# A change to a kernel

A Trainium2 kernel in raw Bass. Each change is traced through the code before it is run; then its result is given, and at the end why.

## The inputs

From the reference program:

~~~python
kernel_name = 'mk_adaln_ffn_d1_seqx_r8_59e4d1'
~~~

The reference program's inputs, by name, type and shape:

~~~text
x: float32 [16, 128, 256]
cond_2048: float32 [16, 256]
L0_cond_ada_w: float32 [256, 1536]
L0_cond_ada_b: float32 [1536]
L0_cond_qkv_w: float32 [256, 6144]
L0_cond_qkv_b: float32 [6144]
L0_cond_out_w: float32 [2048, 256]
L0_cond_out_b: float32 [256]
L0_cond_ffn_w1: float32 [256, 1024]
L0_cond_ffn_b1: float32 [1024]
L0_cond_ffn_w2: float32 [1024, 256]
L0_cond_ffn_b2: float32 [256]
L0_ffn_attn_norm_w: float32 [256]
L0_ffn_q_w: float32 [2048, 256]
L0_ffn_k_w: float32 [512, 256]
L0_ffn_v_w: float32 [512, 256]
L0_ffn_o_w: float32 [256, 2048]
L0_ffn_q_norm_w: float32 [128]
L0_ffn_k_norm_w: float32 [128]
L0_ffn_ffn_norm_w: float32 [256]
L0_ffn_gate_w: float32 [8, 256]
L0_ffn_wg: float32 [8, 176, 256]
L0_ffn_wu: float32 [8, 176, 256]
L0_ffn_wd: float32 [8, 256, 176]
~~~

## The kernel

This version passes the check below. Parts that the changes do not touch are left out, as marked.

~~~python
import concourse.bass as bass
from concourse import mybir
from contextlib import ExitStack
F32 = mybir.dt.float32
F32R = mybir.dt.float32r
BF16 = mybir.dt.bfloat16
I32 = mybir.dt.int32
U32 = mybir.dt.uint32
ALU = mybir.AluOpType
ACT = mybir.ActivationFunctionType
X = mybir.AxisListType.X
B, T, D = 16, 128, 256
P = 128
KD = D // P
GB = 4
NG = B // GB
GT = GB * T
H, DH = 16, 128
# ... lines 19 to 22 left out
E, I = 8, 176
IC = I // 2
CH = 8
BA = 12
BC = (BA, B - BA)
TC = tuple((n * T * 2 - 1) // P + E for n in BC)
# ... lines 29 to 34 stand in the diff
def program(nc, ins, out):
    ctx = ExitStack()
    with ctx:
        place = {}
        cursor = [16512]
        def sb(name, shape, dtype=F32, at=None):
            size = 2 if dtype is BF16 else 4
            for n in shape[1:]:
                size *= n
            size = -(-size // 32) * 32
            if at is None:
                at = cursor[0]
                cursor[0] += size
            place[name] = (at, at + size)
            return nc.alloc_sbuf_tensor_at(name, shape, dtype, offset=at)
        def sem(name):
            return ctx.enter_context(nc.semaphore(name))
        xres = sb("xres", [P, B, D])
# ... lines 53 to 55 left out
        gate = sb("gate", [P, GB, D])
        xn = sb("xn", [P, GB, D], at=place["gate"][0])
        obias = sb("obias", [P, D])
        ident = sb("ident", [P, P])
# ... lines 60 to 74 left out
        W = cursor[0]
# ... lines 76 to 116 left out
        W2 = W + 112 * KB
# ... lines 118 to 145 left out
        probs = sb("probs", [P, GB, E], at=W2 + 47 * KB)
        early = place["act_t"][0]
        w3_hi = [sb("w3_hi0", [P, E, 2 * I], F32R, at=W), sb("w3_hi1", [P, E, 2 * I], F32R, at=W + 64 * KB)]
        w3_lo = [sb("w3_lo0", [P, E, 2 * I], F32R, at=W + 11 * KB), sb("w3_lo1", [P, E, 2 * I], F32R, at=early + 4 * KB)]
        w3_raw = [sb("w3_raw0", [P, E, 2 * I], at=W + 11 * KB), sb("w3_raw1", [P, E, 2 * I], at=early + 4 * KB)]
        wd_hi = sb("wd_hi", [IC, E, 2, D], F32R, at=W + 32 * KB)
        wd_lo = sb("wd_lo", [IC, E, 2, D], F32R, at=W + 48 * KB)
# ... lines 153 to 160 stand in the diff
        iota_i = sb("iota_i", [P, 32], I32, at=W + 27 * KB)
        iota = sb("iota", [P, 32], at=W + 27 * KB + 128)
        before = sb("before", [P, E, E], at=W + 27 * KB + 256)
        rw = sb("rw", [P, KD, E], at=W + 27 * KB + 512)
# ... lines 165 to 170 left out
        count = sb("count", [P, 3, E], at=W + 30 * KB + 800)
        slot = sb("slot", [P, BA, E], at=W + 31 * KB)
        two = sb("two", [P, 2, BA], at=W + 31 * KB + 384)
        index = sb("index", [P, 2, B], U32, at=W + 31 * KB + 480)
        weight = sb("weight", [P, 2, B], at=W + 31 * KB + 608)
        tile_f = sb("tile_f", [P, 32], at=W + 31 * KB + 736)
        tile_e = sb("tile_e", [P, NT], I32, at=W + 27 * KB + 768)
        e_base = sb("e_base", [P, E], at=W + 30 * KB + 896)
# ... lines 179 to 181 left out
        base_i = sb("base_i", [P, 32], I32, at=W + 26 * KB)
        above = sb("above", [P, E, BA], at=place["gt"][0])
        prefix = sb("prefix", [P, E, E], at=place["eq"][0])
        match = sb("match", [P, 2, BA, E], at=place["gt"][0])
# ... lines 186 to 208 stand in the diff
        d_ada1, d_ada2 = sem("d_ada1"), sem("d_ada2")
        d_ring = [sem(f"d_ring{c}") for c in range(H // 2)]
        PAIR = 48
        d_scratch = sem("d_scratch")
        d_gate = sem("d_gate")
        d_wq, d_wkv, d_oproj, d_rope = sem("d_wq"), sem("d_wkv"), sem("d_oproj"), sem("d_rope")
        d_w3 = [sem(f"d_w3{k}") for k in range(KD)]
# ... lines 216 to 223 stand in the diff
        w_lo1p = sem("w_lo1p")
        def lo1(c, i):
            return (w_lo1p, 3 * c + i + 1) if c < 2 else (w_lo1, 3 * (c - 2) + i + 1)
# ... lines 227 to 233 stand in the diff
        a_q, a_k, a_v, a_mx, a_ex, a_ri, a_pn, a_pt, a_oh, a_ol = (
            sem(f"a_{x}") for x in ("q", "k", "v", "mx", "ex", "ri", "pn", "pt", "oh", "ol"))
        r_gb, r_b, r_mul, r_x = sem("r_gb"), sem("r_b"), sem("r_mul"), sem("r_x")
        f_up, f_dp, f_g, f_h, f_l = (sem(f"f_{x}") for x in ("up", "dp", "g", "h", "l"))
        w_ohi3, w_olo3 = sem("w_ohi3"), sem("w_olo3")
        w_hi3, w_lo3, g_tab = sem("w_hi3"), sem("w_lo3"), sem("g_tab")
        g_kp, g_vp, g_qp, g_tp, g_qtp, g_op, g_pvp, g_ktp, g_sp = (
            sem(f"g_{x}") for x in ("kp", "vp", "qp", "tp", "qtp", "op", "pvp", "ktp", "sp"))
        g_ex, g_ksq, g_sq, g_ph, g_vh, g_qt, g_oh, g_kt = (
            sem(f"g_{x}") for x in ("ex", "ksq", "sq", "ph", "vh", "qt", "oh", "kt"))
        g_x, g_mx, g_nb, g_kb, g_qb, g_ks, g_kr, g_pl, g_ss, g_ri, g_vl, g_ol = (
            sem(f"g_{x}") for x in ("x", "mx", "nb", "kb", "qb", "ks", "kr", "pl", "ss", "ri", "vl", "ol"))
        g_ka, g_rk, g_kv, g_qr, g_rq, g_qv, g_pn = (
            sem(f"g_{x}") for x in ("ka", "rk", "kv", "qr", "rq", "qv", "pn"))
        w_hi4, w_lo4 = sem("w_hi4"), sem("w_lo4")
        e_xp, e_xh, e_xl, e_gu, e_sg, e_h, e_hp, e_hh, e_hl, e_dp, e_o = (
            sem(f"e_{x}") for x in ("xp", "xh", "xl", "gu", "sg", "h", "hp", "hh", "hl", "dp", "o"))
# ... lines 251 to 262 stand in the diff
                self.n, self.g, self.kind, self.part = n, g, kind, part
        def background_norm(g, h, first):
            if first and 3 <= h < 3 + 4 * (NG - 1):
                return NormJob(1 + (h - 3) // 4, 1 + (h - 3) // 4, 0, (h - 3) % 4)
# ... lines 267 to 308 left out
        def _(sp):
# ... lines 310 to 312 left out
            def load_pair(c):
                hs, cs = slice(2 * c, 2 * c + 2), slice(2 * DH * c, 2 * DH * (c + 1))
                sp.dma_start(wqk_raw[:, hs], ins["wqk"][:, hs]).then_inc(d_ring[c], 16)
                sp.dma_start(wv_raw[:, :, cs], ins["wv"][:, :, cs]).then_inc(d_ring[c], 16)
                sp.dma_start(wo_raw[:, hs], ins["wo"][:, hs]).then_inc(d_ring[c], 16)
            load_x(0)
            sp.dma_start(cond_t[:], ins["cond_t"]).then_inc(d_first, 16)
            sp.dma_start(ada_bt[:], ins["ada_bt"]).then_inc(d_first, 16)
            sp.dma_start(bqkv[:], ins["bqkv"]).then_inc(d_first, 16)
            sp.dma_start(ada_w[:, :, 0:2 * D], ins["ada_w"][:, :, 0:2 * D]).then_inc(d_ada1, 16)
            load_pair(0)
            load_pair(1)
            sp.dma_start(ada_w[:, :, 2 * D:], ins["ada_w"][:, :, 2 * D:]).then_inc(d_ada2, 16)
# ... lines 326 to 335 left out
            sp.dma_start(gates_dram, gates[:]).then_inc(d_scratch, 16)
            sp.wait_ge(d_scratch, 16)
            sp.wait_ge(n_tp, 2 * NG)
            sp.dma_start(gate[:], gates_dram[0:GB, 0, :].partition_broadcast(P)).then_inc(d_gate, 16)
            for g in range(1, NG):
                sp.wait_ge(n_tp, 2 * (NG + g))
                sp.dma_start(gate[:], gates_dram[bass.ds(g * GB, GB), 0, :].partition_broadcast(P)).then_inc(d_gate, 16)
            sp.wait_ge(a_kp, 3 * H + 8)
            sp.dma_start(w1_raw[:], ins["w1"]).then_inc(d_w1, 16)
            sp.dma_start(w2_raw[:], ins["w2"]).then_inc(d_w2, 16)
            sp.wait_ge(a_vp, NG * H)
            sp.dma_start(wkv_raw[:], ins["wkv"]).then_inc(d_wkv, 16)
            sp.dma_start(wq_raw[:], ins["wq"]).then_inc(d_wq, 16)
            sp.wait_ge(a_op, NG * H)
            sp.dma_start(wo2_raw[:], ins["wo2"]).then_inc(d_oproj, 16)
            sp.dma_start(rope[:], ins["qk_norm"].partition_broadcast(P)).then_inc(d_rope, 16)
            sp.dma_start(cos_sin[:], ins["cos_sin"]).then_inc(d_rope, 16)
# ... lines 353 to 355 left out
            sp.dma_start(gate[:], gates_dram[0:GB, 1, :].partition_broadcast(P)).then_inc(d_gate, 16)
            for g in range(1, NG):
                sp.wait_ge(n_tp, 2 * (2 * NG + g))
                sp.dma_start(gate[:], gates_dram[bass.ds(g * GB, GB), 1, :].partition_broadcast(P)).then_inc(d_gate, 16)
            sp.wait_ge(f_up, NG * NF)
            sp.wait_ge(f_dp, NG * NF)
# ... lines 362 to 380 stand in the diff
                    sp.wait_ge(g_ss, NG * 4 * GB)
                    sp.wait_ge(g_ktp, B)
                    sp.wait_ge(s_v, S_LIST)
                    sp.wait_ge(d_send[0], 16 * 2 * BC[0])
                if i == TC[0]:
# ... lines 386 to 415 stand in the diff
            nc.gpsimd.memset(neg_half[:], -0.5).then_inc(consts, 1)
            nc.gpsimd.memset(ident[:], 0.0).then_inc(consts, 1)
            nc.gpsimd.memset(eps[:], EPS).then_inc(consts, 1)
            pool.wait_ge(consts, 3)
            nc.gpsimd.affine_select(out=ident[:], in_=ident[:], compare_op=ALU.not_equal, fill=1.0, base=0,
                                    pattern=[[-1, P]], channel_multiplier=1).then_inc(consts, 1)
            def norm(n, rms=False):
                pool.wait_ge(n_st, n + 1)
                nc.gpsimd.tensor_tensor(vare[:], mv[:, :, 1], eps[:, 0:GB], ALU.add).then_inc(n_ve, 1)
                if rms:
                    nc.gpsimd.tensor_tensor(mean2[:], mv[:, :, 0], mv[:, :, 0], ALU.mult).then_inc(n_m2, 1)
                    pool.wait_ge(n_m2, 2 * (n - 2 * NG) + 1)
                    pool.wait_ge(n_ve, n + 1)
                    nc.gpsimd.tensor_tensor(vare[:], vare[:], mean2[:], ALU.add).then_inc(n_m2, 1)
                    pool.wait_ge(n_m2, 2 * (n - 2 * NG) + 2)
# ... lines 431 to 437 left out
            def residual_bias(r, g, gb):
                pool.wait_ge(d_gate, 16 * (r + 1))
                for b in range(GB):
                    nc.gpsimd.tensor_tensor(gb[:], gate[:, b], obias[:], ALU.mult).then_inc(r_gb, 1)
                    xs = xres[:, bass.ds(g * GB + b, 1), :].rearrange("p a d -> p (a d)")
                    pool.wait_ge(r_gb, GB * r + b + 1)
                    nc.gpsimd.tensor_tensor(xs, xs, gb[:], ALU.add).then_inc(r_b, 1)
                    if b < GB - 1:
                        pool.wait_ge(r_b, GB * r + b + 1)
            def normalise(n, h):
                pool.wait_ge(a_ri, n + 1)
                nc.gpsimd.tensor_tensor(p1[:, h % 2], p1[:, h % 2],
                                        rinv[:, h % 2].unsqueeze(2).broadcast_to([P, GB, T]),
                                        ALU.mult).then_inc(a_pn, 1)
# ... lines 452 to 470 left out
            nc.gpsimd.memset(mask_f[:], 0.0).then_inc(consts, 1)
            pool.wait_ge(consts, 5)
            nc.gpsimd.affine_select(out=mask_f[:], in_=mask_f[:], compare_op=ALU.is_ge, fill=-1e30, base=0,
                                    pattern=[[-1, T]], channel_multiplier=1).then_inc(consts, 1)
# ... lines 475 to 479 left out
            def send(r, j):
                b, k = j // 2, j % 2
                c = r // (NG - 1)
                if j == 0:
                    if r == 0:
                        pool.wait_ge(d_scratch, 48)
# ... lines 486 to 505 stand in the diff
                    pool.wait_ge(g_kb, s.seq + 1)
                    nc.gpsimd.tensor_tensor(kr[:], kr[:], kb[:], ALU.add).then_inc(g_ka, 1)
                if s.new():
                    pool.wait_ge(g_qb, n + 1)
                    nc.gpsimd.tensor_tensor(qr[:, s.u % 2], qr[:, s.u % 2], rb[:], ALU.add).then_inc(g_qr, 1)
                if s.live(3):
                    pool.wait_ge(g_ri, n - 2)
                    nc.gpsimd.tensor_tensor(p2[:, (s.u - 3) % 2], p2[:, (s.u - 3) % 2],
                                            rinv[:, (s.u - 3) % 2].unsqueeze(2).broadcast_to([P, REP, T]),
                                            ALU.mult).then_inc(g_pn, 1)
                if s.new():
# ... lines 517 to 519 left out
                    nc.gpsimd.tensor_tensor(q_ve[:, s.u % 2], q_ms[:, s.u % 2], eps[:, 0:REP], ALU.add).then_inc(g_qv, 1)
# ... lines 521 to 524 left out
                if new_seq:
# ... lines 526 to 528 left out
                    nc.gpsimd.tensor_tensor(k_ve[:], k_ms[:], eps[:, 0:HKV], ALU.add).then_inc(g_kv, 1)
# ... lines 530 to 535 left out
                if s.g == NG - 1 and W31_STEP <= s.u < W31_STEP + 4:
                    for t in (2 * (s.u - W31_STEP), 2 * (s.u - W31_STEP) + 1):
                        pool.wait_ge(w_hi4, E + t + 1)
                        nc.gpsimd.tensor_tensor(w3_lo[1][:, t], w3_raw[1][:, t], w3_hi[1][:, t].bitcast(F32),
                                                ALU.subtract).then_inc(w_lo4p, 1)
                if s.g >= 2 and 1 <= s.u <= 8:
                    send(s.g - 2, s.u - 1)
                if s.u == 4 * GB:
                    for j in range(3):
                        send(NG - 2, j)
                if s.u == 4 * GB + 1:
                    for j in range(3, 6):
                        send(NG - 2, j)
# ... lines 549 to 562 stand in the diff
                    pool.wait_ge(g_x, B)
                if g == NG - 1:
                    pool.wait_ge(n_xn, 4 * NG)
                xg = xres[:, g * GB:(g + 1) * GB]
# ... lines 567 to 586 stand in the diff
                nc.scalar.activation(probs[:], probs[:], ACT.Exp).then_inc(t_ex, 1)
            def cur(c, g):
                for k in range(KD):
                    nc.scalar.activation(cur_hi[:, k], act_t[:, k, bass.ds(g * GT, GT)], ACT.Copy).then_inc(c_hi, 1)
            def split_pair(c):
                hs, cs = slice(2 * c, 2 * c + 2), slice(2 * DH * c, 2 * DH * (c + 1))
                act.wait_ge(d_ring[c], PAIR)
                if c == 4:
                    act.wait_ge(ada_p, 2)
                    act.wait_ge(ada_s, 9)
                    act.wait_ge(d_scratch, 16)
# ... lines 598 to 600 left out
            act.wait_ge(d_first, 48)
# ... lines 602 to 651 left out
            def split3(c):
                act.wait_ge(d_wkv, 16)
                nc.scalar.activation(wkv_hi[:, :, bass.ds(c * 256, 256)], wkv_raw[:, :, bass.ds(c * 256, 256)],
                                     ACT.Copy).then_inc(w_hi3, 1)
                act.wait_ge(d_wq, 16)
                nc.scalar.activation(wq_hi[:, :, bass.ds(c * 512, 512)], wq_raw[:, :, bass.ds(c * 512, 512)],
                                     ACT.Copy).then_inc(w_hi3, 1)
            def split_out(c):
                act.wait_ge(d_oproj, 16)
# ... lines 661 to 705 left out
            def step(s):
# ... lines 707 to 739 left out
                if s.live(5):
                    act.wait_ge(g_pvp, n - 4)
                    if s.had(6):
                        act.wait_ge(g_op, n - 5)
# ... lines 744 to 777 left out
                if late_chunk(s.u):
                    act.wait_ge(d_wd, 16)
# ... lines 780 to 785 left out
            def gate_silu(i):
# ... lines 787 to 789 left out
                nc.scalar.activation(sg[:, i % 2], bank[1 + i % 2][:, 0:I], ACT.Silu).then_inc(e_sg, 1)
# ... lines 791 to 795 left out
            def expert_out(i):
                act.wait_ge(e_dp, i + 1)
                if i >= NO:
                    act.wait_ge(d_eo[i % NO], 16 * (i // NO))
                nc.scalar.activation(eo[:, i % NO], bank[4 + i % 2][:, 0:D], ACT.Copy).then_inc(e_o, 1)
# ... lines 801 to 817 left out
        def _(dve):
# ... lines 819 to 832 left out
            def norm_apply_rms(n, g):
                dve.wait_ge(n_rs, n + 1)
                for b in range(GB):
                    last = nc.vector.tensor_scalar(xn[:, b], xres[:, bass.ds(g * GB + b, 1), :].rearrange("p a d -> p (a d)"),
                                                   rstd[:, b:b + 1], None, ALU.mult)
                last.then_inc(n_xn, 1)
            def norm_rows(n, g):
                dve.wait_ge(n_rs, n + 1)
# ... lines 841 to 847 stand in the diff
                dve.wait_ge(n_tp, 2 * n + k + 1)
                nc.vector.tensor_copy(h_t[:, k], src[:]).then_inc(n_ev, 1)
            def norm_weight(n, g, k, kind, src):
                dve.wait_ge(n_tp, 2 * n + k + 1)
                nc.vector.tensor_scalar(span(act_t, k, g), src[:], norm_w[:, kind, k:k + 1], None,
                                        ALU.mult).then_inc(n_ev, 1)
            def norm_ada(n, g, k, kind, src):
# ... lines 855 to 860 left out
            def routing_part(r, part, src=None):
                p = probs[:]
                wide = [P, GB, E]
                if part == 0:
                    lg = src[:, 0:GB * E].rearrange("p (b e) -> p b e", b=GB)
                    dve.wait_ge(t_ltp, r + 1)
                    nc.vector.tensor_reduce(r4[:, 0], lg, X, ALU.max).then_inc(t_v0, 1)
                    dve.wait_ge(t_v0, 2 * r + 1)
                    nc.vector.tensor_tensor(p, lg, r4[:, 0].unsqueeze(2).broadcast_to(wide), ALU.subtract).then_inc(t_v0, 1)
                    return
                done = [(0, 4, 7)[part - 1]]
                def after():
                    dve.wait_ge(t_v, r * RV + done[0])
                def inc(i):
                    done[0] += 1
                    i.then_inc(t_v, 1)
# ... lines 877 to 897 left out
                if part == 3:
# ... lines 899 to 915 left out
                    nc.vector.tensor_tensor(comb[:, bass.ds(r * GB, GB), :], p, r4[:, 1].unsqueeze(2).broadcast_to(wide),
                                            ALU.mult).then_inc(t_cb, 1)
            def place_rows(r, part):
                sl, tw = slot[:, r * GB:(r + 1) * GB], two[:, :, r * GB:(r + 1) * GB]
                done = [GS * r + part]
                def after():
                    dve.wait_ge(s_v, done[0])
                def inc(i):
                    done[0] += 1
                    i.then_inc(s_v, 1)
                if part == 0:
                    dve.wait_ge(s_rank, r + 1)
                    inc(nc.vector.tensor_tensor(sl, bank[2][:, 0:GB * E].rearrange("p (b e) -> p b e", e=E),
                                                e_base[:].unsqueeze(1).broadcast_to([P, GB, E]), ALU.add))
                    return
                after()
                inc(nc.vector.tensor_tensor(sl, sl, picked[:, 0, 1:GB + 1], ALU.mult))
                after()
                nc.vector.tensor_reduce(tw[:, 1], sl, X, ALU.max)
                inc(nc.vector.tensor_reduce(tw[:, 0], sl, X, ALU.add))
# ... lines 936 to 941 stand in the diff
                inc(nc.vector.scalar_tensor_tensor(
                    out=above[:, :, 0:n], in0=total.unsqueeze(2).broadcast_to([P, E, n]), scalar=1.0 / P,
                    in1=iota[:, 0:n].unsqueeze(1).broadcast_to([P, E, n]), op0=ALU.mult, op1=ALU.is_gt))
                after()
                inc(nc.vector.tensor_reduce(count[:, 0], above[:, :, 0:n], X, ALU.add))
                after()
                inc(nc.vector.tensor_tensor(prefix[:], count[:, 0].unsqueeze(1).broadcast_to([P, E, E]), before[:],
                                            ALU.mult))
                after()
                inc(nc.vector.tensor_reduce(count[:, 1], prefix[:], X, ALU.add))
                after()
            def tile_experts(c, after, inc):
                tiles, t0 = TC[c], TC[0] * c
                inc(nc.vector.tensor_tensor(count[:, 2], count[:, 0], count[:, 1], ALU.add))
                after()
                inc(nc.vector.tensor_tensor(
# ... lines 958 to 966 stand in the diff
                    mt, sl.unsqueeze(1).broadcast_to([P, 2, n, E]), tw.unsqueeze(3).broadcast_to([P, 2, n, E]),
                    ALU.is_equal))
                after()
                inc(nc.vector.tensor_tensor(
                    mt, mt, comb[:, b0:b0 + n].unsqueeze(1).broadcast_to([P, 2, n, E]), ALU.mult))
                after()
                inc(nc.vector.tensor_reduce(weight[:, :, b0:b0 + n], mt, X, ALU.add))
            def first_tiles(part):
                done = [(3 * GS, S_LIST)[part]]
                def after():
                    dve.wait_ge(s_v, done[0])
                def inc(i):
                    done[0] += 1
                    i.then_inc(s_v, 1)
                after()
                if part == 0:
                    tiles = TC[0]
# ... lines 984 to 1000 left out
            def last_tiles(part):
# ... lines 1002 to 1004 left out
                def after():
                    dve.wait_ge(s_v, done[0])
                def inc(i):
                    done[0] += 1
                    i.then_inc(s_v, 1)
                sl, tw = slot[:, 0:n], two[:, :, 0:n]
                after()
                if part == 0:
                    dve.wait_ge(s_rank, NG)
                    counts(1, ranks[:, n * E:(n + 1) * E], n, after, inc)
                    inc(nc.vector.scalar_tensor_tensor(
                        out=sl, in0=count[:, 1].unsqueeze(1).broadcast_to([P, n, E]), scalar=float(P),
                        in1=ranks[:, 0:n * E].rearrange("p (b e) -> p b e", e=E), op0=ALU.mult, op1=ALU.add))
                    after()
                    inc(nc.vector.tensor_tensor(sl, sl, picked[:, 1, 1:n + 1], ALU.mult))
                    after()
                    nc.vector.tensor_reduce(two[:, 1, 0:n], sl, X, ALU.max)
                    inc(nc.vector.tensor_reduce(two[:, 0, 0:n], sl, X, ALU.add))
# ... lines 1023 to 1028 stand in the diff
                    tile_experts(1, after, inc)
                    assert done[0] == S_LIST1
                if part == 2:
                    weights(1, BA, n, after, inc)
                    assert done[0] == S_WEIGHT1
# ... lines 1034 to 1038 left out
            def residual_scale(r, j):
                dve.wait_ge(r_b, GB * (r + 1))
                nc.vector.tensor_tensor(gate[:, 2 * j:2 * j + 2], bank[6 + j][:].rearrange("p (b d) -> p b d", b=2),
                                        gate[:, 2 * j:2 * j + 2], ALU.mult).then_inc(r_mul, 1)
            def residual_add(r, g):
                for j in range(2):
                    xs = xres[:, bass.ds(g * GB + 2 * j, 2), :]
                    dve.wait_ge(r_mul, 2 * r + j + 1)
                    nc.vector.tensor_tensor(xs, xs, gate[:, 2 * j:2 * j + 2], ALU.add).then_inc(r_x, 1)
            def ada_vectors(chunks):
                for i, c in chunks:
                    for k in range(KD):
                        nc.vector.tensor_scalar(ada_t[:, i, k], bank[7][:, (i * KD + k) * B:(i * KD + k + 1) * B],
                                                ada_bt[:, c * KD + k:c * KD + k + 1], float(i % 2),
                                                ALU.add, ALU.add).then_inc(ada_s, 1)
# ... lines 1054 to 1063 left out
            dve.wait_ge(d_first, 48)
# ... lines 1065 to 1085 left out
            def attention1(g, first):
                for h in range(H):
# ... lines 1088 to 1113 left out
                    nc.vector.tensor_scalar(k1[:, h % 2], bank[1][:], bqkv[:, 1, h:h + 1], None, ALU.add).then_inc(a_k, 1)
                    if first and h == 2:
# ... lines 1116 to 1118 left out
                        nc.vector.tensor_tensor(gates[:], bank[6][0:B, :].rearrange("b (c d) -> b c d", c=2), ada_bg[:],
                                                ALU.add).then_inc(ada_s, 1)
# ... lines 1121 to 1148 left out
            def split_out(c):
                tiles = bass.ds(c * 4, 4)
# ... lines 1151 to 1171 left out
            def ffn1(g, first):
                done = NG - 1 if first else g - 1
                for f in range(NF):
# ... lines 1175 to 1203 left out
                    if f == 6:
                        split3(g)
                        if first:
                            dve.wait_ge(d_rope, 32)
                            for i in range(4):
                                nc.vector.scalar_tensor_tensor(out=rope[:, i], in0=rope[:, i], scalar=SCALE if i < 2 else 1.0,
                                                               in1=cos_sin[:, i % 2], op0=ALU.mult,
                                                               op1=ALU.mult).then_inc(g_tab, 1)
                            dve.wait_ge(consts, 6)
                            nc.vector.tensor_copy(mask[:].rearrange("p (j s) -> p j s", j=REP),
                                                  mask_f[:].unsqueeze(1).broadcast_to([P, REP, T])).then_inc(g_tab, 1)
                            nc.vector.tensor_copy(ident_b[:], ident[:]).then_inc(g_tab, 1)
# ... lines 1216 to 1224 left out
            dve.wait_ge(g_tab, 6)
            def rotate(out_cos, out_sin, src, table, cos_free, sin_free, done):
# ... lines 1227 to 1233 left out
                nc.vector.tensor_tensor(out_sin.rearrange("p (h c d) -> p h c d", c=2, d=DH // 2),
                                        src.rearrange("p (h c d) -> p h c d", c=2, d=DH // 2)[:, :, ::-1, :],
                                        rope[:, table + 1].rearrange("p (c d) -> p c d", c=2).unsqueeze(1)
                                        .broadcast_to([P, 4, 2, DH // 2]), ALU.mult).then_inc(done, 1)
            def step(s):
# ... lines 1239 to 1245 left out
                if s.first and s.u == 2:
                    dve.wait_ge(f_dp, NG * NF)
                    residual_scale(2 * NG - 1, 0)
                    residual_scale(2 * NG - 1, 1)
# ... lines 1250 to 1261 stand in the diff
                    else:
                        dve.wait_ge(g_x, GB * s.g)
                if s.live(3):
                    dve.wait_ge(g_sp, n - 2)
                    nc.vector.tensor_reduce(nmax[:, (s.u - 3) % 2], bank[3][:].rearrange("p (j s) -> p j s", j=REP), X,
# ... lines 1267 to 1269 left out
                    nc.vector.tensor_tensor(nb[:, (s.u - 3) % 2], nmax[:, (s.u - 3) % 2], rq[:, (s.u - 3) % 4],
                                            ALU.mult).then_inc(g_nb, 1)
# ... lines 1272 to 1278 left out
                if s.new() and s.kv == 1:
# ... lines 1280 to 1282 left out
                    nc.vector.tensor_tensor(kh, kh, rk[:].unsqueeze(2).broadcast_to([P, HKV, DH]),
                                            ALU.mult).then_inc(g_kr, 1)
# ... lines 1285 to 1293 left out
                if new_seq:
                    dve.wait_ge(g_ksq, s.seq + 1)
                    nc.vector.tensor_reduce(k_ms[:], ksq[:].rearrange("p (h d) -> p h d", d=DH), X,
                                            ALU.add).then_inc(g_ks, 1)
                if s.new():
# ... lines 1299 to 1301 left out
                    nc.vector.tensor_reduce(q_ms[:, s.u % 2], sq[:].rearrange("p (h d) -> p h d", d=DH), X,
                                            ALU.add).then_inc(g_ss, 1)
# ... lines 1304 to 1306 left out
                if s.kv == 1 and s.had(9):
                    dve.wait_ge(g_op, 4 * (s.seq - 1))
                    xs = xres[:, bass.ds(s.seq - 2, 1), :].rearrange("p a d -> p (a d)")
                    nc.vector.tensor_tensor(xs, xs, bank[7][:, 0:D], ALU.add).then_inc(g_x, 1)
# ... lines 1311 to 1317 left out
                if s.u == 9:
                    if s.first:
                        norm_apply_rms(prev, done)
                    else:
                        if s.g >= 2:
                            dve.wait_ge(d_send[0], 16 * 2 * GB * (s.g - 1))
# ... lines 1324 to 1344 left out
                if s.u == 4 * GB + 4:
                    dve.wait_ge(g_x, B - 1)
                    for b in range(GB - 1):
                        nc.vector.bn_stats(bn[:, b], xres[:, BA + b])
                if s.u == 4 * GB + 6:
                    dve.wait_ge(g_x, B)
                    nc.vector.bn_stats(bn[:, GB - 1], xres[:, B - 1]).then_inc(n_bn, 1)
# ... lines 1352 to 1360 left out
                if late_chunk(s.u):
                    tiles = late_chunk(s.u)
                    dve.wait_ge(w_hi4, 2 * E + s.u - 4 * GB)
                    nc.vector.tensor_tensor(wd_lo[:, tiles], wd_raw[:, tiles], wd_hi[:, tiles].bitcast(F32),
                                            ALU.subtract).then_inc(w_lo4, 1)
            def x_lo(i):
                dve.wait_ge(e_xh, i + 1)
                if i >= 2:
# ... lines 1369 to 1374 stand in the diff
                    dve.wait_ge(e_hp, i - 1)
                nc.vector.tensor_tensor(h3[:, i % 2], sg[:, i % 2], bank[1 + i % 2][:, I:2 * I],
                                        ALU.mult).then_inc(e_h, 1)
            def h_lo3(i):
                dve.wait_ge(e_hh, i + 1)
                if i >= 2:
                    dve.wait_ge(e_dp, i - 1)
                nc.vector.tensor_tensor(ht_lo[:, i % 2], bank[3][0:IC, 0:D],
                                        ht_hi[:, i % 2].bitcast(F32), ALU.subtract).then_inc(e_hl, 1)
            def result(b):
# ... lines 1385 to 1406 stand in the diff
                    dve.wait_ge(d_send[0], 16 * 2 * BC[0])
                    norm_rows(last_norm, NG - 1)
                if i in (5, 6):
                    rows_turned(last_norm, NG - 1, i - 5, bank[i + 1])
# ... lines 1411 to 1419 left out
                if i >= FETCHED:
                    result(i - FETCHED)
            for b in range(NT + 3 - FETCHED, B):
                result(b)
# ... lines 1424 to 1431 stand in the diff
                    for k in range(KD):
                        for j in range(KD):
                            last = pe.matmul(bank[7][:, (i * KD + k) * B:(i * KD + k + 1) * B],
                                             ada_w[:, j, c * D + k * P:c * D + (k + 1) * P], cond_t[:, j],
                                             start=(j == 0), stop=(j == KD - 1))
                return last
            pe.wait_ge(d_first, 48)
            pe.wait_ge(d_ada1, 16)
            ada_columns(((0, 0), (1, 1))).then_inc(ada_p, 1)
            pe.wait_ge(consts, 4)
# ... lines 1442 to 1492 left out
            def attention1(g, first):
                for h in range(H):
# ... lines 1495 to 1537 left out
                    if first and h == 1:
                        pe.wait_ge(d_ada2, 16)
# ... lines 1540 to 1620 left out
            def router_product(r, dst):
                pe.wait_ge(d_router, 32)
# ... lines 1623 to 1640 left out
            def step(s):
# ... lines 1642 to 1656 left out
                def output_product():
# ... lines 1658 to 1671 left out
                    last.then_inc(g_op, 1)
                def values():
# ... lines 1674 to 1679 left out
                    if s.u == 0 and s.g >= 2:
                        pe.wait_ge(s_v, GS * (s.g - 2) + 1)
# ... lines 1682 to 1763 left out
            def tile_turned(i):
                pe.wait_ge(d_ring[i % NX], PAIR + 16 * (i // NX + 1))
# ... lines 1766 to 1774 left out
            def gate_up(i):
                if i == 0:
                    pe.wait_ge(w_lo4, E)
                    pe.wait_ge(w_lo4p, E)
                    pe.wait_ge(g_kt, B)
                if i in (0, TC[0]):
                    pe.wait_ge(s_v, S_LIST if i == 0 else S_LIST1)
# ... lines 1782 to 1803 left out
            def expert_down(i, e):
# ... lines 1805 to 1810 left out
                if i >= 2:
                    pe.wait_ge(e_o, i - 1)
# ... lines 1813 to 1830 left out
            for i in range(len(DRAIN), NT + 3):
                expert(i)
                if i == 5:
                    pe.wait_ge(g_ol, NG * 4 * GB)
                    pe.wait_ge(g_x, B)
# ... lines 1836 to 1845 left out
def layout(a):
# ... lines 1847 to 1852 left out
    rows = lambda w: w.T.reshape(KD, P, -1).transpose(1, 0, 2)
# ... lines 1854 to 1895 left out
~~~

## The check

Each version is built for the chip and then run in the instruction-level simulator with its race detector on. The run must end, and the outputs must be finite and agree with the reference within bounds. A version can fail by a data race, a semaphore race, a deadlock, NaN or inf, wrong values, a read of memory that it has not written, or a refusal by the build. The simulator fills memory that was never written with NaN and refuses most reads of bytes that still belong to an earlier tile. The race detector takes semaphore waits and drains, with what follows from them, as order. Queue order serves between TensorE's matmuls and transposes, except in the row-tile case below; on another engine it does not order a compute instruction's write after an earlier compute instruction's read, whatever the distance. It also counts as data races, when nothing orders them, two engines on one PSUM bank and 32-partition quadrant, reads included; two matmuls from different row tiles of one tiling mode into one bank and quadrant; and two Pool instructions in which different Q7 cores both read or both write the same 16 partitions, the cores being counted from each operand's start partition. A wait on an engine's compute instruction covers its earlier compute instructions. Most reads of SBUF or PSUM bytes last written under another tensor's name are refused, padding included.

## Change 1, to the kernel above

~~~diff
--- before.py
+++ after.py
@@ -29,6 +29,7 @@
 NT = sum(TC)
 CAP = BA * T
 ROWS = (E * CAP + (E - 1) * P, TC[1] * P)
+DW = D + 2
 SCALE = DH ** -0.5
 EPS = 1e-6
 KB = 1024
@@ -153,8 +154,14 @@
         wd_raw = sb("wd_raw", [IC, E, 2, D], at=W + 48 * KB)
         h_t = sb("h_t", [P, KD, GT], at=early)
         lt = sb("lt", [E, GT], at=W + 22 * KB)
+        empty = sb("empty", [P, DW], at=W + 22 * KB)
         w_row = sb("w_row", [P, D], at=W + 24 * KB)
-        zeros = sb("zeros", [P, D], at=W + 25 * KB)
+        code_i = sb("code_i", [P, GB + 1], I32, at=W + 25 * KB)
+        code = sb("code", [P, GB + 1], at=W + 25 * KB + 32)
+        low = sb("low", [P, GB, E - 1], at=W + 25 * KB + 64)
+        etile = sb("etile", [P, NT], at=W + 25 * KB + 256)
+        goal = sb("goal", [P, 8], U32, at=W + 25 * KB + 512)
+        rows = sb("rows", [P, GB, DW], at=place["gate"][0])
         tri_f = sb("tri_f", [P, P], at=W + 26 * KB)
         tri = sb("tri", [P, P], BF16, at=W + 26 * KB + 512)
         ones = sb("ones", [P, P], BF16, at=W + 26 * KB + 768)
@@ -186,23 +193,19 @@
         passed = sb("passed", [P, TC[0], E - 1], at=place["eq"][0])
         ahead = sb("ahead", [P, TC[0], E - 1], at=place["gt"][0])
         NX, NO = 6, 4
-        xs = sb("xs", [P, NX, D], at=W2 + 4 * KB)
+        xs = sb("xs", [P, NX, DW], at=W2 + 4 * KB)
         xt_hi = sb("xt_hi", [P, 2, KD * P], F32R, at=place["cur_hi"][0])
         xt_lo = sb("xt_lo", [P, 2, KD * P], F32R, at=place["cur_hi"][0] + 2 * KB)
         ht_hi = sb("ht_hi", [IC, 2, 2 * P], F32R, at=place["cur_lo"][0])
         ht_lo = sb("ht_lo", [IC, 2, 2 * P], F32R, at=place["cur_lo"][0] + 2 * KB)
-        sg = sb("sg", [P, 2, I], at=W2 + 10 * KB)
-        h3 = sb("h3", [P, 2, I], at=W2 + 13 * KB)
+        sg = sb("sg", [P, 2, I], at=W2 + 10 * KB + 64)
+        h3 = sb("h3", [P, 2, I], at=W2 + 13 * KB + 64)
         eo = sb("eo", [P, NO, D], at=W + 75 * KB)
-        got_t = sb("got_t", [P, 2, B, D], at=W + 80 * KB)
+        got_t = sb("got_t", [P, B, 2, D], at=W + 80 * KB)
         x0 = sb("x0", [P, B, D], at=W2 + 16 * KB)
-        def got(k, b):
-            return got_t[:, k, b]
-        def got_sem(b):
-            return (d_got[b // GB], 2 * GB * 16) if b < BA else (d_got[b - 9], 2 * 16)
         bank = [ctx.enter_context(nc.psum_tensor(f"bank{i}", [P, 512], F32)) for i in range(8)]
-        xs_dram = [nc.dram_tensor(f"token_scratch{c}", (n, D), F32).ap() for c, n in enumerate(ROWS)]
-        eo_dram = [xs_dram[0], nc.dram_tensor("expert_scratch1", (ROWS[1], D), F32).ap()]
+        xs_dram = [nc.dram_tensor(f"token_scratch{c}", (n, DW), F32).ap() for c, n in enumerate(ROWS)]
+        y_dram = nc.dram_tensor("expert_scratch", ((B + 1) * 2 * T, D), F32).ap()
         gates_dram = nc.dram_tensor("gates_scratch", (B, 2, D), F32).ap()
         d_x = [sem(f"d_x{g}") for g in range(NG)]
         d_first, d_small = sem("d_first"), sem("d_small")
@@ -216,8 +219,10 @@
         d_wd, d_router = sem("d_wd"), sem("d_router")
         d_send = [sem(f"d_send{c}") for c in range(2)]
         d_eo = [sem(f"d_eo{s}") for s in range(4)]
-        d_got = [sem(f"d_got{b}") for b in range(7)]
+        d_got = [sem(f"d_got{b}") for b in range(B - BA)]
         d_w1, d_w2 = sem("d_w1"), sem("d_w2")
+        got_at = [(d_w1, 16), (d_w2, 16), (d_wq, 16), (d_wkv, 16), (d_oproj, 16), (d_ada1, 16), (d_ada2, 16), (d_rope, 32),
+                  (d_first, 48), (d_gate, 16 * 2 * NG), (d_router, 32), (d_wd, 16)] + [(d, 0) for d in d_got]
         d_out = sem("d_out")
         consts, ada_p, ada_s, bq_s = sem("consts"), sem("ada_p"), sem("ada_s"), sem("bq_s")
         w_hi1, w_lo1 = sem("w_hi1"), sem("w_lo1")
@@ -227,7 +232,7 @@
         w_hi2, w_lo2 = sem("w_hi2"), sem("w_lo2")
         n_bn, n_st, n_ve, n_rs, n_xn, n_tp, n_ev = (
             sem(f"n_{x}") for x in ("bn", "st", "ve", "rs", "xn", "tp", "ev"))
-        n_m2, n_row = sem("n_m2"), sem("n_row")
+        n_m2 = sem("n_m2")
         c_hi, c_lo = sem("c_hi"), sem("c_lo")
         a_qp, a_kp, a_vp, a_sp, a_tp, a_pvp, a_op = (
             sem(f"a_{x}") for x in ("qp", "kp", "vp", "sp", "tp", "pvp", "op"))
@@ -251,12 +256,12 @@
         t_lp, t_lt, t_ltp, t_ex, t_v0, t_v, t_cb = (
             sem(f"t_{x}") for x in ("lp", "lt", "ltp", "ex", "v0", "v", "cb"))
         s_rank, s_v = sem("s_rank"), sem("s_v")
-        w_lo4p = sem("w_lo4p")
+        w_lo4p, s_goal = sem("w_lo4p"), sem("s_goal")
         r_in, m_y = sem("r_in"), sem("m_y")
         RV = 11
-        GS = 5
+        GS = 7
         S_LIST, S_WEIGHT = 3 * GS + 13, 3 * GS + 16
-        S_INDEX1, S_LIST1, S_WEIGHT1 = S_WEIGHT + 9, S_WEIGHT + 13, S_WEIGHT + 16
+        S_INDEX1, S_LIST1, S_WEIGHT1 = S_WEIGHT + 11, S_WEIGHT + 15, S_WEIGHT + 18
         block = ctx.enter_context(nc.Block())
         class NormJob:
             def __init__(self, n, g, kind, part):
@@ -362,19 +367,14 @@
             sp.dma_start(w3_raw[0][:], ins["w3"][0]).then_inc(d_w3[0], 16)
             sp.dma_start(rw[:], ins["rw"]).then_inc(d_router, 16)
             sp.dma_start(w_row[:], ins["w_row"].partition_broadcast(P)).then_inc(d_router, 16)
-            sp.wait_ge(consts, 11)
+            sp.wait_ge(g_tab, 11)
             for c in range(2):
                 sp.dma_start(xs_dram[c].rearrange("(j p) d -> p j d", p=P),
-                             zeros[:].unsqueeze(1).broadcast_to([P, ROWS[c] // P, D])).then_inc(d_scratch, 16)
+                             empty[:].unsqueeze(1).broadcast_to([P, ROWS[c] // P, DW])).then_inc(d_scratch, 16)
             sp.wait_ge(c_lo, KD * 3 * NG)
             sp.dma_start(w3_raw[1][:], ins["w3"][1]).then_inc(d_w3[1], 16)
             sp.wait_ge(g_qp, NG * 4 * GB)
             sp.dma_start(wd_raw[:], ins["wd"]).then_inc(d_wd, 16)
-            def rows(dram, i):
-                if i >= TC[0]:
-                    return dram[1][(i - TC[0]) * P:(i - TC[0] + 1) * P]
-                at = sp.value_load(base_i[0:1, i:i + 1], min_val=0, max_val=ROWS[0] - P)
-                return dram[0][bass.ds(at, P)]
             def load_tile(i):
                 if i == 0:
                     sp.wait_ge(g_qr, NG * 4 * GB)
@@ -386,30 +386,51 @@
                     sp.wait_ge(d_send[1], 16 * 2 * BC[1])
                 if i >= NX:
                     sp.wait_ge(e_xp, i - NX + 1)
-                sp.dma_start(xs[:, i % NX], rows(xs_dram, i)).then_inc(d_ring[i % NX], 16)
-            def store_tile(i):
-                sp.wait_ge(e_o, i + 1)
-                sp.dma_start(rows(eo_dram, i), eo[:, i % NO]).then_inc(d_eo[i % NO], 16)
+                    sp.wait_ge(s_goal, i - NX + 1)
+                if i < TC[0]:
+                    at = sp.value_load(base_i[0:1, i:i + 1], min_val=0, max_val=ROWS[0] - P)
+                    sp.dma_start(xs[:, i % NX], xs_dram[0][bass.ds(at, P)]).then_inc(d_ring[i % NX], 16)
+                else:
+                    at = (i - TC[0]) * P
+                    sp.dma_start(xs[:, i % NX], xs_dram[1][at:at + P]).then_inc(d_ring[i % NX], 16)
+            def load_result(b):
+                if b == 0:
+                    sp.wait_ge(g_op, NG * 4 * GB)
+                if b in (0, BA):
+                    last = (TC[0] if b == 0 else NT) - 1
+                    for s in range(NO):
+                        sp.wait_ge(d_eo[s], 16 * ((last - s) // NO + 1))
+                sp.dma_start(got_t[:, b], y_dram[2 * T * b:2 * T * (b + 1)].rearrange("(t k) d -> t k d", k=2)
+                             ).then_inc(got_at[b][0], 16)
+            def store_result(b):
+                sp.wait_ge(m_y, 2 * b + 2)
+                sp.dma_start(out[b], xres[:, b]).then_inc(d_out, 16)
             def load_input(g):
                 if g == 0:
                     sp.wait_ge(g_sp, NG * 4 * GB)
                     sp.wait_ge(g_pvp, NG * 4 * GB)
                 sp.dma_start(x0[:, g * GB:(g + 1) * GB],
                              ins["x"][g * GB:(g + 1) * GB].rearrange("b t d -> t b d")).then_inc(d_x[g], 16)
+            LOADED, STORED = TC[0] + 5, TC[0] + 10
             for i in range(NX - 1):
                 load_tile(i)
             for i in range(NT):
                 if i + NX - 1 < NT:
                     load_tile(i + NX - 1)
-                if i >= 4:
-                    store_tile(i - 4)
                 if i in (8, 11, 14, 17):
                     load_input((i - 8) // 3)
-            for i in range(NT - 4, NT):
-                store_tile(i)
-            for b in range(B):
-                sp.wait_ge(m_y, 2 * b + 2)
-                sp.dma_start(out[b], xres[:, b]).then_inc(d_out, 16)
+                if i >= LOADED:
+                    load_result(i - LOADED)
+                if i >= STORED:
+                    store_result(i - STORED)
+            for b in range(NT - LOADED, BA):
+                load_result(b)
+            for b in range(NT - STORED, BA):
+                store_result(b)
+            for b in range(BA, B):
+                load_result(b)
+            for b in range(BA, B):
+                store_result(b)
             sp.wait_ge(d_out, 16 * B)
         @block.gpsimd
         def _(pool):
@@ -486,20 +507,22 @@
                     pool.wait_ge(s_v, S_INDEX1 if c else GS * (r + 1))
                 nc.gpsimd.indirect_dma_start(
                     out=xs_dram[c], out_offset=bass.IndirectOffsetOnAxis(ap=index[:, k, r * GB + b:r * GB + b + 1], axis=0),
-                    in_=xn[:, b], in_offset=None).then_inc(d_send[c], 16)
+                    in_=rows[:, b], in_offset=None).then_inc(d_send[c], 16)
             def experts_constants():
                 pool.wait_ge(f_dp, NG * NF)
                 nc.gpsimd.memset(before[:], 1.0).then_inc(consts, 1)
                 nc.gpsimd.memset(tri_f[:], 1.0).then_inc(consts, 1)
                 nc.gpsimd.memset(ones[:], 1.0).then_inc(consts, 1)
                 nc.gpsimd.memset(picked[:], 0.0).then_inc(consts, 1)
-                nc.gpsimd.memset(zeros[:], 0.0).then_inc(consts, 1)
+                nc.gpsimd.memset(empty[:], 0.0).then_inc(consts, 1)
                 pool.wait_ge(consts, 11)
                 nc.gpsimd.affine_select(out=before[:], in_=before[:], compare_op=ALU.is_gt, fill=0.0, base=0,
                                         pattern=[[1, E], [-1, E]], channel_multiplier=0).then_inc(consts, 1)
                 nc.gpsimd.affine_select(out=tri_f[:], in_=tri_f[:], compare_op=ALU.is_gt, fill=0.0, base=0,
                                         pattern=[[1, P]], channel_multiplier=-1).then_inc(consts, 1)
                 nc.gpsimd.iota(iota_i[:], pattern=[[1, 32]], base=0, channel_multiplier=0).then_inc(consts, 1)
+                nc.gpsimd.iota(code_i[:, 0:GB], pattern=[[2 * T, GB]], base=0, channel_multiplier=2).then_inc(consts, 1)
+                nc.gpsimd.iota(code_i[:, GB:GB + 1], pattern=[[1, 1]], base=2 * T * B, channel_multiplier=2).then_inc(consts, 1)
             def step(s):
                 n, new_seq = s.n, s.new() and s.kv == 0
                 if new_seq:
@@ -549,14 +572,12 @@
                 if s.u == 4 * GB + 2:
                     for j in range(6, 8):
                         send(NG - 2, j)
-            def fetch(b):
-                for k in range(2):
-                    nc.gpsimd.indirect_dma_start(
-                        out=got(k, b), out_offset=None, in_=eo_dram[0 if b < BA else 1],
-                        in_offset=bass.IndirectOffsetOnAxis(ap=index[:, k, b:b + 1], axis=0)).then_inc(got_sem(b)[0], 16)
-            def stored(last):
-                for s in range(NO):
-                    pool.wait_ge(d_eo[s], 16 * ((last - s) // NO + 1))
+            def deliver(i):
+                pool.wait_ge(e_o, i + 1)
+                pool.wait_ge(s_goal, i + 1)
+                nc.gpsimd.indirect_dma_start(
+                    out=y_dram, out_offset=bass.IndirectOffsetOnAxis(ap=goal[:, i % 8:i % 8 + 1], axis=0),
+                    in_=eo[:, i % NO], in_offset=None).then_inc(d_eo[i % NO], 16)
             def add_input(g):
                 pool.wait_ge(d_x[g], 32)
                 if g == 0:
@@ -567,20 +588,18 @@
                 nc.gpsimd.tensor_tensor(xg, xg, x0[:, g * GB:(g + 1) * GB], ALU.add).then_inc(r_in, 1)
             attention2(step)
             norm(4 * NG - 1, True)
-            for j in range(2 * GB):
-                send(NG - 1, j)
-            for g in range(NG):
-                add_input(g)
-            stored(TC[0] - 1)
-            for b in range(BA):
-                fetch(b)
-            stored(NT - 1)
-            for b in range(BA, B):
-                fetch(b)
+            for i in range(NT):
+                deliver(i)
+                if 9 <= i < 9 + 2 * GB:
+                    send(NG - 1, i - 9)
+                if i in (18, 20, 22, 24):
+                    add_input((i - 18) // 2)
         @block.scalar
         def _(act):
             def logits_copy(r, src):
                 act.wait_ge(t_lp, r + 1)
+                if r == 0:
+                    act.wait_ge(d_scratch, 48)
                 nc.scalar.activation(lt[:], src[0:E, :], ACT.Copy).then_inc(t_lt, 1)
             def router_exp(r):
                 act.wait_ge(t_v0, 2 * r + 2)
@@ -841,7 +860,7 @@
                 dve.wait_ge(d_router, 32)
                 for b in range(GB):
                     last = nc.vector.scalar_tensor_tensor(
-                        out=xn[:, b], in0=xres[:, bass.ds(g * GB + b, 1), :].rearrange("p a d -> p (a d)"),
+                        out=rows[:, b, 0:D], in0=xres[:, bass.ds(g * GB + b, 1), :].rearrange("p a d -> p (a d)"),
                         scalar=rstd[:, b:b + 1], in1=w_row[:], op0=ALU.mult, op1=ALU.mult)
                 last.then_inc(n_xn, 1)
             def rows_turned(n, g, k, src):
@@ -936,6 +955,11 @@
                 after()
                 inc(nc.vector.tensor_tensor(tw[:, 0], tw[:, 0], tw[:, 1], ALU.subtract))
                 after()
+                nc.vector.tensor_scalar(rows[:, :, D + 1], code[:, 0:GB], float(2 * T * GB * r), None, ALU.add)
+                inc(nc.vector.tensor_tensor(low[:], tw[:, 0].unsqueeze(2).broadcast_to([P, GB, E - 1]),
+                                            e_base[:, 1:E].unsqueeze(1).broadcast_to([P, GB, E - 1]), ALU.is_ge))
+                after()
+                inc(nc.vector.tensor_reduce(rows[:, :, D], low[:], X, ALU.add))
                 inc(nc.vector.tensor_copy(index[:, :, r * GB:(r + 1) * GB], tw))
                 assert done[0] == GS * (r + 1)
             def counts(c, total, n, after, inc):
@@ -958,9 +982,9 @@
                     passed[:, 0:tiles], count[:, 2, 0:E - 1].unsqueeze(1).broadcast_to([P, tiles, E - 1]),
                     iota[:, 0:tiles].unsqueeze(2).broadcast_to([P, tiles, E - 1]), ALU.is_le))
                 after()
-                inc(nc.vector.tensor_reduce(tile_f[:, 0:tiles], passed[:, 0:tiles], X, ALU.add))
+                inc(nc.vector.tensor_reduce(etile[:, t0:t0 + tiles], passed[:, 0:tiles], X, ALU.add))
                 after()
-                inc(nc.vector.tensor_copy(tile_e[:, t0:t0 + tiles], tile_f[:, 0:tiles]))
+                inc(nc.vector.tensor_copy(tile_e[:, t0:t0 + tiles], etile[:, t0:t0 + tiles]))
             def weights(c, b0, n, after, inc):
                 sl, tw, mt = slot[:, 0:n], two[:, :, 0:n], match[:, :, 0:n]
                 inc(nc.vector.tensor_tensor(
@@ -1023,6 +1047,12 @@
                     after()
                     inc(nc.vector.tensor_tensor(two[:, 0, 0:n], two[:, 0, 0:n], two[:, 1, 0:n], ALU.subtract))
                     after()
+                    nc.vector.tensor_scalar(rows[:, :, D + 1], code[:, 0:GB], float(2 * T * BA), None, ALU.add)
+                    inc(nc.vector.scalar_tensor_tensor(
+                        out=low[:], in0=count[:, 1, 1:E].unsqueeze(1).broadcast_to([P, GB, E - 1]), scalar=float(P),
+                        in1=two[:, 0, 0:n].unsqueeze(2).broadcast_to([P, GB, E - 1]), op0=ALU.mult, op1=ALU.is_le))
+                    after()
+                    inc(nc.vector.tensor_reduce(rows[:, :, D], low[:], X, ALU.add))
                     inc(nc.vector.tensor_copy(index[:, :, BA:B], tw))
                     assert done[0] == S_INDEX1
                 if part == 1:
@@ -1250,12 +1280,15 @@
                 if s.first and s.u == 5:
                     residual_add(2 * NG - 1, NG - 1)
                 if s.first and s.u == 14:
-                    dve.wait_ge(consts, 14)
+                    dve.wait_ge(consts, 16)
                     nc.vector.tensor_copy(tri[:], tri_f[:]).then_inc(g_tab, 1)
                     nc.vector.tensor_copy(iota[:], iota_i[:]).then_inc(g_tab, 1)
                     dve.wait_ge(g_tab, 8)
                     nc.vector.tensor_scalar(e_base[:], iota[:, 0:E], float(CAP), None, ALU.mult).then_inc(g_tab, 1)
-                    dve.wait_ge(g_tab, 9)
+                    nc.vector.tensor_copy(code[:], code_i[:]).then_inc(g_tab, 1)
+                    dve.wait_ge(g_tab, 10)
+                    nc.vector.tensor_copy(empty[:, D + 1:DW], code[:, GB:GB + 1]).then_inc(g_tab, 1)
+                    dve.wait_ge(g_tab, 11)
                 if s.u == 7:
                     if s.first:
                         dve.wait_ge(r_x, 4 * NG)
@@ -1369,6 +1402,10 @@
                     dve.wait_ge(e_gu, i - 1)
                 nc.vector.tensor_tensor(xt_lo[:, i % 2], bank[0][:, 0:D],
                                         xt_hi[:, i % 2].bitcast(F32), ALU.subtract).then_inc(e_xl, 1)
+            def goals(i):
+                c = i % NX
+                nc.vector.scalar_tensor_tensor(out=goal[:, i % 8:i % 8 + 1], in0=xs[:, c, D:D + 1], scalar=etile[:, i:i + 1],
+                                               in1=xs[:, c, D + 1:DW], op0=ALU.not_equal, op1=ALU.add).then_inc(s_goal, 1)
             def hidden(i):
                 dve.wait_ge(e_sg, i + 1)
                 if i >= 2:
@@ -1385,22 +1422,23 @@
                 xb = xres[:, b]
                 dve.wait_ge(r_in, b // GB + 1)
                 dve.wait_ge(s_v, S_WEIGHT if b < BA else S_WEIGHT1)
-                dve.wait_ge(*got_sem(b))
-                nc.vector.scalar_tensor_tensor(out=xb, in0=got(0, b), scalar=weight[:, 0, b:b + 1], in1=xb,
+                dve.wait_ge(got_at[b][0], got_at[b][1] + 16)
+                nc.vector.scalar_tensor_tensor(out=xb, in0=got_t[:, b, 0], scalar=weight[:, 0, b:b + 1], in1=xb,
                                                op0=ALU.mult, op1=ALU.add).then_inc(m_y, 1)
                 dve.wait_ge(m_y, 2 * b + 1)
-                nc.vector.scalar_tensor_tensor(out=xb, in0=got(1, b), scalar=weight[:, 1, b:b + 1], in1=xb,
+                nc.vector.scalar_tensor_tensor(out=xb, in0=got_t[:, b, 1], scalar=weight[:, 1, b:b + 1], in1=xb,
                                                op0=ALU.mult, op1=ALU.add).then_inc(m_y, 1)
             def expert(i):
                 if i < NT:
                     x_lo(i)
+                    goals(i)
                 if 0 <= i - 1 < NT:
                     hidden(i - 1)
                 if 0 <= i - 2 < NT:
                     h_lo3(i - 2)
             attention2(step, expert)
             last_norm = 4 * NG - 1
-            FETCHED = TC[0] + 9
+            FETCHED = TC[0] + 7
             for i in range(len(DRAIN), NT + 3):
                 expert(i)
                 if i == 4:
@@ -1424,8 +1462,9 @@
         @block.tensor
         def _(pe):
             def norm_transposes(n, k, dst):
+                src = xn if n < 3 * NG else rows
                 for b in range(GB):
-                    last = pe.transpose(dst[:, b * T:(b + 1) * T], xn[:, b, k * P:(k + 1) * P], ident[:])
+                    last = pe.transpose(dst[:, b * T:(b + 1) * T], src[:, b, k * P:(k + 1) * P], ident[:])
                 last.then_inc(n_tp, 1)
             def ada_columns(chunks):
                 for i, c in chunks:
~~~

### Trace

1. The hunks in order.
- `DW = D + 2` = 258, for `xs_dram`, `xs`, `empty` and `rows`.
- `empty` shares `W+22KB` with `lt`. `code_i`, `code`, `low`, `etile`, `goal` take the place of `zeros`. `rows` lies over `gate`/`xn`.
- `xs` grows, `sg` and `h3` move 64 bytes, `got_t` becomes [P,B,2,D], `y_dram` replaces `eo_dram`.
- `got_at` reuses twelve old DMA semaphores. `n_row` goes and `s_goal` arrives. `GS` becomes 7, the `S_*1` offsets shift by 2.
- SP waits `g_tab` 11, fills DRAM from `empty`, loads results with plain DMAs and stores outputs inside the tile loop.
- Pool sends `rows`, makes two more iotas, and runs `deliver(i)` scatters in place of `fetch`.
- ACT waits `d_scratch` 48 before the first `lt`.
- DVE writes columns D and D+1, `etile`, `code`, the code in `empty`, and `goals(i)`. PE transposes `rows` for n >= 3*NG.

2. Space. TC[0] = 3071//128+8 = 31, TC[1] = 7+8 = 15, NT = 46. From W+25KB: `code_i` 0–32, `code` 32–64, `low` 64–192, `etile` 256–448, `goal` 512–544. All end before `tri_f`. `empty` takes 1056 bytes and ends below `w_row`. `xs` is 6*1032 = 6192, rounded to 6208, so W2+4096+6208 = W2+10304, exactly where `sg` starts. `h3` ends at W2+14784, below `x0` at 16384. The older tenant at W2+10240..10304 is in lines left out.

3. Does `rows` fit `gate`? It takes 4*258*4 = 4128 bytes against 4096, so `rows[:,3,250:258]` lands on `obias[0:8]`. The printed reader of `obias` is `residual_bias`. `residual_scale(2*NG-1, ..)` on DVE waits `r_b` for all of those, and `norm_rows` comes later on DVE. No later printed read of `obias` exists.

4. `empty`. The Pool memset is among consts 7–11. The affine selects and `iota_i` bring it to 14, and the two new iotas to 16; DVE waits 16. `g_tab`: 6, then tri 7, iota 8, e_base 9, code 10, wait 10, empty 11. SP waits 11, so the DMA reads a complete row. `lt` overwrites it only after `d_scratch` 48 = gates 16 + two fills 32.

5. `place_rows` counts: slot 1, mult 2, reduces 3, subtract 4, `low` 5, column D 6, index 7 = GS. `after()` separates `low` from its reduce. The D+1 write precedes increment 5, so `send`'s wait on `GS*(r+1)` covers it. `last_tiles(0)` adds two increments, as does `S_INDEX1` (+9 to +11). The previous send's read of `rows` is closed for g >= 2 by the `d_send[0]` wait at u == 9, ahead of the next norm; the last group waits for 16*2*12.

6. Values. `tw[:,0]` is sum minus max, the lower slot, so column D counts the bases e = 1..7 at or below it, giving the lower expert. `goals` computes (expert != tile expert) + code: k = 0 for the lower expert, 1 for the other. Codes are 2T*b + 2p, matching `"(t k) d -> t k d"`. For the last four sequences `P*count[:,1]` is the exclusive prefix, and an expert without tiles does not alter the count for a real slot. An empty row has code 4096+2p, at most 4351 after the add, and `y_dram` has 17*256 = 4352 rows. In bounds.

7. `goal` and `xs` reuse. `goals(0)` follows `x_lo(0)`, whose `e_xh` wait descends from PE's `d_ring` wait. `load_tile(6)` waits `e_xp` 1 and `s_goal` 1, so both slot readers are done. `goal` has 8 columns: goals(8) needs deliver(0) finished. `expert_out(4)` waits `d_eo[0]` 16, but its place before ACT's copy for tile 8 is in lines left out; a three-step pipeline would put it at step 7, which suffices.

8. Semaphore reuse. Bases: `d_first` 3*16 = 48, `d_rope` 32, `d_gate` 8*16 = 128, `d_router` 32, the others 16. The second increments start in `load_result`, which waits for the deliveries through tile 30. The late waits, such as `d_router` 32 in the last `norm_rows`, come much earlier. For last = 30 the `d_eo` thresholds are 8, 8, 8, 7 times 16, and each slot is serial because `expert_out(i)` waits for its previous delivery. The Trainium skill's warning about two DMAs in flight sharing one semaphore is therefore met.

9. Deadlock? SP i=36 issues load_tile(41), then load_result(0) after deliver(30). DVE result(0) stands at step 38, after goals(38). SP i=41 has no tile left to load; it issues load_result(5) and waits for result(0). At i=45 it issues load_result(9), then store_result(4). DVE step 48 needs load_result(10), which follows directly. load_result(12) waits for deliver(45), which no result after result(8) blocks. Pool's send at i=9 needs the last norm, finished before the delivery loop, and `S_INDEX1`; load_tile(31) comes only at SP i=26. No cycle appears in the printed lines.

10. Do two deliveries touch one row of `y_dram`? Real rows are unique by token and k. Empty rows go to 4096+2p+(0 or 1), a number that depends on the partition and not on the tile. The 31 first tiles are an upper bound: 3072 rows over eight experts fill 24 tiles plus rounding, about 28. The rest count as expert 7 with only empty rows, and each writes all of 4096+2p+1. The partial tiles of the second chunk, about 128 rows per expert, add nearby collisions.

11. Is deliver(29) ordered after deliver(28)? Pool waits `e_o` 30 and `s_goal` 30. `expert_out(29)` waits `d_eo[1]` at 112, which is deliver(25). Nothing waits for deliver(28), (27) or (26); the first reuse wait is four tiles away. Both DMAs are on the Pool queue, yet the Trainium skill states under DMA that two DMAs through the same engine are not ordered and only the completion semaphore orders them. Two unordered writes thus reach the same DRAM rows.

12. Could the check overlook it? The rows are never read, so values stay right. The earlier `send` scatters are also unordered and pass, but they name distinct rows. That rules out a conflict claimed over the whole tensor, and leaves open whether scatter rows are followed exactly or not at all. Followed exactly, tiles 28 to 30 conflict.

13. Weighing. Counts, slots, bounds and values hold in the printed lines. The remaining fault is the dump area shared by successive `deliver` scatters without a wait, with nearly certain overlap among the surplus tiles. The forecast is a data race in `y_dram`, with real doubt whether the detector resolves indirect rows; otherwise the version would likely pass.

Verdict before the run: it fails with a data race (chance of passing: 48 in 100).

### Result

The version failed with a data race.

~~~text
RaceCondition: Single-core race (core 0)
WRITE(expert_scratch) without proper synchronization with prior op WRITE(expert_scratch) that updates d_eo2 to 64, but this WRITE only waited on d_eo2 >= 48. Both are SDMA packets (numbered per (queue, engine) ring, over the whole run, in the order their producers registered them): prior is packet #43 on SWDGE queue 0 (qPoolDynamic) engine 8; current is packet #47 on SWDGE queue 0 (qPoolDynamic) engine 8: same ring (engine 8), but no packet from #43 up to (not including) #47 carries DMB or WB, and a bit on the later packet itself orders nothing before it. Remedy: DMB or WB on the earlier packe [cut]
Prior Instruction I-2213 :  PL DMACopy out=[dt.float32@expert_scratch_set:[[256, 4352], [1, 256]]] in=[dt.float32@eo_196_set+512:[[1024, 128], [1, 256]], dt.uint32@goal_157_set+6:[[8, 128], [1, 1]], R[Pool_last_index_2211]] queue=qPoolDynamic mode=Copy oob_is_err=True cce_op=AluOpType.bypass single_packet=False ant_dge_precooked=False  update:S[d_eo2]+=16
Current Instruction I-2229 :  PL DMACopy out=[dt.float32@expert_scratch_set:[[256, 4352], [1, 256]]] in=[dt.float32@eo_196_set:[[1024, 128], [1, 256]], dt.uint32@goal_157_set:[[8, 128], [1, 1]], R[Pool_last_index_2227]] queue=qPoolDynamic mode=Copy oob_is_err=True cce_op=AluOpType.bypass single_packet=False ant_dge_precooked=False  update:S[d_eo0]+=16
~~~

## Trying a fix

Steps 10 and 11 found it. Prior, `goal` column 6 with `d_eo2` reaching 64, is `deliver(14)`; current, column 0, is `deliver(16)`, both writing shared dump rows. The remedy text is cut. One wait per `deliver` on the preceding delivery orders all; slot waits are four tiles away.

~~~diff
--- before.py
+++ after.py
@@ -576,4 +576,6 @@
                 pool.wait_ge(e_o, i + 1)
                 pool.wait_ge(s_goal, i + 1)
+                if i > 0:
+                    pool.wait_ge(d_eo[(i - 1) % NO], 16 * ((i - 1) // NO + 1))
                 nc.gpsimd.indirect_dma_start(
                     out=y_dram, out_offset=bass.IndirectOffsetOnAxis(ap=goal[:, i % 8:i % 8 + 1], axis=0),
~~~

Each scatter is issued only after the full increment of the one before it, so by induction after all earlier ones. The awaited DMA is already issued, so no cycle arises, and the next increment of that semaphore follows the wait in Pool order. No space or count changes. The risk left is a second fault that this race hid, such as the reuse of `goal` columns, the reused semaphores in `got_at`, or a former tenant beside `xs`; the printed lines speak against each. Chance of passing: 82 in 100.

The patched version passed the check.

The patched version passed; it was not run on a chip. Its wait cures the fault: no two deliveries are in flight together. It gives up their overlap, even where their rows differ. Four dump areas chosen by `i % NO` would leave only same-slot collisions, which `expert_out`'s wait orders. "the printed lines speak against each" is false for the former tenant beside `xs` and for the reuse of `goal` columns: the tenant's lines are left out, and so is the order in which ACT runs `expert_out(4)` and its copy for tile 8, so both were guesses.

## Why change 1 failed

The deciding rule is in the Trainium skill's DMA text: sharing a queue, ring or DMA engine does not order two writes; the completion semaphore does. Before the change no dump rows existed: `store_tile` wrote each tile whole to its own block, at `base_i` or `(i - TC[0]) * P`; that the `base_i` blocks are disjoint is likely, as their lines are left out.

By the code, a chip's outputs would not suffer: `load_result` reads rows 0 to 4095 only, real rows are distinct, and either order leaves unread junk.

The trace in hindsight. The forecast was right. Steps 10 and 11 decided it: shared dump rows, and no wait on the preceding deliveries.

Step 12, "tiles 28 to 30 conflict", missed the earlier pair: the run stopped at 14 and 16. Step 10 named partial tiles only for "the second chunk", though the first chunk has them too. Its "depends on the partition and not on the tile" is not exact either: the 0 or 1 added to 4096+2p is 0 for a tile of expert 0 and 1 for every other tile, so empty rows collide among the tiles of experts 1 to 7, or among those of expert 0.

Step 9's "the last norm, finished before the delivery loop" is false: only DVE's statistics and Pool's part are. `norm_rows(last_norm, NG - 1)` stands in DVE's expert loop after `i == 4`, and nothing printed puts it before `deliver(0)`. No harm shows in the patched version's run.

The runs settle step 12's doubt: the race report shows that scatter rows are not ignored, and the `send` scatters, unordered among themselves but with distinct rows, pass in the patched version. Steps 2 and 7 rested partly on left-out lines.

To carry over. When unused rows of indirect scatters are sent to a dump area, check whether the dump index keeps apart all scatters that can be in flight together and, where it does not, whether the completion of each earlier scatter that can name the same row is waited for, partial tiles included.
